# A change to a kernel

A Trainium2 kernel in Tile. Each change is traced through the code before it is run; then its result is given, and at the end why.

## The inputs

From the reference program:

~~~python
kernel_name = 'mk_gnn_resnorm_d2_gnn_r16_d9120f'
def setup_inputs(seed: int=0):
    np.random.seed(seed)
    _w = jnp.asarray
    def _rec_inputs():
        import jax
        import jax.numpy as jnp
        _gk = jax.random.key(seed)
        x = -0.0003713 + 1 * jax.random.normal(jax.random.fold_in(_gk, 1), (6250, 256), jnp.float32)
        src = jax.random.randint(jax.random.fold_in(_gk, 2), (100000,), 0, 6250, jnp.int32)
        dst = jnp.minimum((6250 * jax.random.uniform(jax.random.fold_in(_gk, 3), (100000,)) ** 2.0).astype(jnp.int32), 99999)
        _o = jnp.argsort(dst, stable=True)
        src = src[_o]
        dst = dst[_o]
        edge_type_8 = jax.random.randint(jax.random.fold_in(_gk, 12), (100000,), 0, 8, jnp.int32)
        return (x, src, dst, edge_type_8)
    x, src, dst, edge_type_8 = _rec_inputs()
    def _L0_gnn_setup():
        import jax, jax.numpy as jnp
        import numpy as np
        N, E, D, R, L = (3125, 15625, 256, 8, 3)
        key = jax.random.key(seed)
        k = jax.random.split(key, 7)
        scale = 1.0 / np.sqrt(D)
        x = jax.random.normal(k[0], (N, D), dtype=jnp.float32)
        edge_index = jax.random.randint(k[1], (2, E), 0, N, dtype=jnp.int64)
        edge_type = jax.random.randint(k[2], (E,), 0, R, dtype=jnp.int64)
        W_rel = jax.random.normal(k[3], (L, R, D, D), dtype=jnp.float32) * scale
        W_root = jax.random.normal(k[4], (L, D, D), dtype=jnp.float32) * scale
        bias = jax.random.normal(k[5], (L, D), dtype=jnp.float32) * 0.02
        return {'x': x, 'edge_index': edge_index, 'edge_type': edge_type, 'W_rel': W_rel, 'W_root': W_root, 'bias': bias}
    _L0_gnn_all = _L0_gnn_setup()
    _L0_gnn_in = {k: v for k, v in _L0_gnn_all.items() if k in ('W_rel', 'W_root', 'bias')}
    del _L0_gnn_all
    def _L1_gnn_setup():
        import jax, jax.numpy as jnp
        import numpy as np
        N, IN_CH, HEADS, OUT_CH, E = (3125, 256, 4, 64, 50000)
        key = jax.random.key(seed)
        k1, k2, k3, k4, k5 = jax.random.split(key, 5)
        x = jax.random.normal(k1, (N, IN_CH), dtype=jnp.float32)
        edge_index = jax.random.randint(k2, (2, E), 0, N, dtype=jnp.int64)
        bw = float(np.sqrt(6.0 / (IN_CH + HEADS * OUT_CH)))
        ba = float(np.sqrt(6.0 / (HEADS + OUT_CH)))
        weight = jax.random.uniform(k3, (IN_CH, HEADS * OUT_CH), jnp.float32, -bw, bw)
        attn_l = jax.random.uniform(k4, (HEADS, OUT_CH), jnp.float32, -ba, ba)
        attn_r = jax.random.uniform(k5, (HEADS, OUT_CH), jnp.float32, -ba, ba)
        return {'x': x, 'edge_index': edge_index, 'weight': weight, 'attn_l': attn_l, 'attn_r': attn_r}
    _L1_gnn_all = _L1_gnn_setup()
    _L1_gnn_in = {k: v for k, v in _L1_gnn_all.items() if k in ('weight', 'attn_l', 'attn_r')}
    del _L1_gnn_all
    return {'x': x, 'src': src, 'dst': dst, 'edge_type_8': edge_type_8, 'L0_gnn_W_rel': _L0_gnn_in['W_rel'], 'L0_gnn_W_root': _L0_gnn_in['W_root'], 'L0_gnn_bias': _L0_gnn_in['bias'], 'L1_gnn_weight': _L1_gnn_in['weight'], 'L1_gnn_attn_l': _L1_gnn_in['attn_l'], 'L1_gnn_attn_r': _L1_gnn_in['attn_r']}
~~~

## The kernel

This version passes the check below. Parts that the changes do not touch are left out, as marked.

~~~python
import math
from contextlib import ExitStack
from itertools import chain
import concourse.bass as bass
import concourse.tile as tile
from concourse import bass_isa, mybir
from concourse.bass import ds
from concourse.masks import make_identity
from concourse._compat import with_exitstack
F32 = mybir.dt.float32
I32 = mybir.dt.int32
BF16 = mybir.dt.bfloat16
F32R = mybir.dt.float32r
U8 = mybir.dt.uint8
F16 = mybir.dt.float16
AF = mybir.ActivationFunctionType
ALU = mybir.AluOpType
AX = mybir.AxisListType
PSUM = bass.MemoryType.PSUM
SP = mybir.EngineType.SP
DRAM = bass.MemoryType.DRAM
DVE = mybir.EngineType.DVE
P = 128
EPS = 1e-5
GT = 4
NS = (4, 3)
PAD = 32
MARGIN = 800
CHUNK = 64
HOTS = (128, 192, 192)
FIRST = 32
SELS = 6
LOWS = 3
NEAR = 450
DB = 32
PREP_AT = 151
PIECE = 6
WB = 32
STEP, SLACK, HOT_US, DENSE_US, TURN_US = 5.0, 3.0, 1.9, 0.432, 0.45
AHEAD = 4
ALL, BOTH, HEAD, HEAVY, MID, END = (0, 1, 2), (1, 2), (0,), (0, 3), (1,), (2,)
LEAD = 10
CALM = 8
BEFORE = 6
GWIN = 256
GK = 8
GCW = 512
class Plan:
    def __init__(self, N, E, R):
        self.N, self.E = N, E
        self.NT = (N + P - 1) // P
        self.T = (E + P - 1) // P
        self.CH = (self.T + P - 1) // P
        self.W = []
        for c in range(self.CH * P // WB):
            f = min(1.0, (c + 1) * WB * P / E)
            step = 2.0 * N * f / E
            self.W.append(min(PAD, math.ceil(P * step + 5 * math.sqrt(P) * step + 2)))
        self.WMAX = max(self.W)
        self.THS = [self.skipped(h) for h in HOTS]
        self.TH = min(self.THS)
        self.base = min(HOTS) // P * P
        self.bands = []
        for c in range(max(HOTS) // CHUNK):
            a, b = (E * math.sqrt(n * CHUNK / N) for n in (c, c + 1))
            self.bands.append((max(0, math.floor((a - NEAR - P) / P)),
                               math.ceil((b + NEAR + P) / P)))
        self.TC = self.bands[-1][1]
        self.K1 = self.TC + -self.TC % GT
        mid = (self.T + self.TH) // 2
        self.TM = min(range(mid - 16, mid + 16),
                      key=lambda t: (len(self.shared(t)), abs(t - mid)))
    def reach(self, tiles):
        return {j for t in tiles for j in range(self.touched(t)[0], self.touched(t)[1] + 1)}
    def shared(self, tm):
        return self.reach(range(self.TH, tm)) & self.reach(range(tm, self.T))
    def skipped(self, hot):
        t = 0
        while self.hot_high(t) < hot - 0.01:
            t += 1
        return t - t % GT
    def order(self, th):
# ... lines 83 to 87 left out
        for i, g in enumerate(b):
            while k < len(a) and k * n <= i * len(a):
# ... lines 90 to 120 left out
    attn_r: bass.AP,
    out: bass.AP,
):
    nc = tc.nc
    N, D = x.shape
    E = src.shape[0]
    L, R = w_rel.shape[0], w_rel.shape[1]
    H, DH = attn_l.shape
    KC = D // P
    pl = Plan(N, E, R)
    NT, T, CH, WMAX = pl.NT, pl.T, pl.CH, pl.WMAX
    LAST = N - (NT - 1) * P
    assert R * WMAX * KC <= 512 and E >= NT * P and NT <= P and NT % GT <= 1
    const = ctx.enter_context(tc.tile_pool(name="const", bufs=1))
    dram = ctx.enter_context(tc.tile_pool(name="dram", bufs=1, space=DRAM))
    xs = [x] + [dram.tile([N, D], F32, name=f"x{l}") for l in range(1, L)]
    xb = [dram.tile([N, 3 * D], BF16, name="xb0")] + [dram.tile([N + 1, 3 * D], BF16, name=f"xb{l}") for l in range(1, L)]
    flag = const.tile([1, 1], I32, name="flag")
    fast(tc, const, pl, x, xs, xb, src, dst, edge_type, w_rel, w_root, bias, weight,
         attn_l, attn_r, out, flag)
    bad = nc.values_load(flag[0:1, 0:1], min_val=0, max_val=6 * T)
    with tc.If(bad > 0):
        general(tc, x, src, dst, edge_type, w_rel, w_root, bias, weight, attn_l, attn_r, out)
def fast(tc, const, pl, x, xs, xb, src, dst, edge_type, w_rel, w_root, bias, weight,
         attn_l, attn_r, out, flag):
    nc = tc.nc
    N, D = x.shape
    E = src.shape[0]
    L, R = w_rel.shape[0], w_rel.shape[1]
    H, DH = attn_l.shape
    KC = D // P
    NT, T, CH, WMAX = pl.NT, pl.T, pl.CH, pl.WMAX
    KR = KC * R
    with ExitStack() as top:
        tab = top.enter_context(tc.tile_pool(name="tab", bufs=1))
        ident = tab.tile([P, P], F32, name="ident")
        idx = tab.tile([P, CH * P], I32, name="idx")
        key = tab.tile([P, CH * P], BF16, name="key")
        pos = tab.tile([1, CH * P], I32, name="pos")
        iota_p = tab.tile([P, 1], F32, name="iota_p")
        eps = tab.tile([P, 1], F32, name="eps")
        bias_b = tab.tile([P, L, D], F32, name="bias_b")
        w1x = tab.tile([P, KC, D + 2 * H], F32, name="w1x")
        altab = tab.tile([P, NT, H], F32, name="altab")
        al3 = tab.tile([P, 3, NT, H], BF16, name="al3")
        ga = tab.tile([P, NT, H], F32, name="ga")
        hif = tab.tile([P, NT], F32, name="hif")
        dt = tab.tile([P, NT], F32, name="dt")
        yT0 = tab.tile([P, KC, P], F32, name="yT0")
        A = tab.tile([P, NT, CHUNK * R], U8, name="A")
        psi = top.enter_context(tc.tile_pool(name="psi", bufs=1, space=PSUM))
        iota = psi.tile([P, max(R * WMAX, NT * R)], F32, name="iota")
        hd = tab.tile([P, pl.TC], F32, name="hd")
        key1 = tab.tile([P, pl.K1 - pl.THS[-1]], BF16, name="key1")
        first = [t for _, g in pl.order(pl.THS[-1])[:BEFORE] for t in g]
        away = {t: n for n, t in enumerate(sorted(first))}
        idx1 = tab.tile([P, len(away)], I32, name="idx1")
        rel1 = tab.tile([P, len(away)], F32, name="rel1")
        iota16 = tab.tile([P, NT * R], F16, name="iota16")
        dram = top.enter_context(tc.tile_pool(name="lanes", bufs=1, space=DRAM))
        lane = dram.tile([NT * P], I32, name="lane")
        edges = dram.tile([2 * P * P], I32, name="edges")
        cnts = [dram.tile([P, NT * CHUNK * R], U8, name=f"cnts{c}")
                for c in range(max(HOTS) // CHUNK)]
        with tc.tile_pool(name="ps_p", bufs=2, space=PSUM) as ps_p:
            tables(tc, pl, ps_p, src, dst, edge_type, ident, idx, key, pos, iota, iota_p,
                   lane, edges, hd, key1, iota16, hif, dt, flag, R, H)
        y = dram.tile([NT * P, D], F32, name="y")
        with ExitStack() as s:
            wp = s.enter_context(tc.tile_pool(name="wp", bufs=1))
            sp = s.enter_context(tc.tile_pool(name="sp", bufs=1))
            xp = s.enter_context(tc.tile_pool(name="xp", bufs=3))
            hp = s.enter_context(tc.tile_pool(name="hp", bufs=1))
            ps_w = s.enter_context(tc.tile_pool(name="ps_w", bufs=6, space=PSUM))
            ps_d = s.enter_context(tc.tile_pool(name="ps_d", bufs=1, space=PSUM))
            mp = s.enter_context(tc.tile_pool(name="mp", bufs=7))
            op = s.enter_context(tc.tile_pool(name="op", bufs=AHEAD + 2))
            S = [sp.tile([P, KR, n * P + PAD], F32, name=f"S{f}") for f, n in enumerate(NS)]
            keep = {}
            hold = {j: sp.tile([P, D], F32, name=f"hold{j}") for j in sorted(pl.shared(pl.TM))}
            nc.vector.memset(eps, EPS)
            for t in S:
                nc.scalar.memzero(t)
            nc.sync.dma_start(bias_b, bias.rearrange("l d -> (l d)").partition_broadcast(P))
            fold_weights(tc, mp, w1x, weight, attn_l, attn_r)
            def load_w(l):
                q = nc.sync if l else nc.scalar
                wr = wp.tile([P, KC, R, D], F32, name="wr")
                wo = wp.tile([P, KC, D], F32, name="wo")
                for k in range(KC):
                    q.dma_start(
                        wr[:, k], w_rel[l, :, k * P:(k + 1) * P, :].rearrange("r p e -> p r e"))
                    q.dma_start(wo[:, k], w_root[l, k * P:(k + 1) * P, :])
                return wr, wo
            with tc.manual_schedule():
                keep.update(
                    tick=[0], moved=[pl.T, pl.TM], want=[HEAD], job=[], stored=[set() for _ in range(L)],
                    left=[h // CHUNK * KC * ((NT + GT - 1) // GT) for h in HOTS],
                    cleared=[[] for _ in range(L)], summed=[[] for _ in range(L)])
                for l in range(L):
                    groups = pl.order(pl.THS[l])
                    ready = {}
                    for i, (f, g) in enumerate(groups):
                        for j in pl.reach(g):
                            ready[f, j] = i
                    assert (1, 0) not in ready
                    ready[1, 0] = max(ready[1, 3] + 6, ready[1, 1] - 12 + 4 * (l == 0))
                    opn = layer(
                        tc, pl, l, l == L - 1, groups, ready, S, hold, A, hd, key1, edges, cnts, flag,
                        idx, key, pos, iota, iota16, ident, load_w, bias_b, x, xs, xb, eps, w1x, altab, y,
                        (al3, ga, hif, yT0, lane, dst, iota_p), (away, idx1, rel1), keep,
                        mp, op, xp, hp, ps_w, ps_d, H)
        with tc.manual_schedule():
            attention(tc, pl, opn, A, al3, ga, hif, dt, yT0, iota, ident, eps, w1x, altab, y, out, H)
def tables(tc, pl, ps_t, src, dst, edge_type, ident, idx, key, pos, iota, iota_p, lane, edges, hd,
           key1, iota16, hif, dt, flag, R, H):
    nc = tc.nc
    E, NT, T, CH, WMAX = pl.E, pl.NT, pl.T, pl.CH, pl.WMAX
    TF = E // P
    with tc.tile_pool(name="prep", bufs=1) as prep:
        make_identity(nc, ident)
        row = prep.tile([P, iota.shape[1]], F32, name="row")
        nc.gpsimd.iota(row, pattern=[[1, iota.shape[1]]], base=0, channel_multiplier=0,
                       allow_small_or_imprecise_dtypes=True)
        nc.gpsimd.iota(iota_p, pattern=[[0, 1]], base=0, channel_multiplier=1,
                       allow_small_or_imprecise_dtypes=True)
        tn = prep.tile([P, CH], F32, name="tn")
        nc.gpsimd.iota(tn, pattern=[[P, CH]], base=0, channel_multiplier=1,
                       allow_small_or_imprecise_dtypes=True)
        nc.scalar.copy(iota, row)
        nc.scalar.copy(iota16, row[:, :NT * R])
        raw, flt = [], []
        for i, (a, eng) in enumerate(((src, nc.sync), (dst, nc.scalar), (edge_type, nc.sync))):
            r = prep.tile([P, CH, P], I32, name=f"raw{i}")
            nc.vector.memset(r[:, CH - 1], 0)
            n = TF - (CH - 1) * P
            if n:
                eng.dma_start(r[:n, CH - 1],
                              a[(CH - 1) * P * P:TF * P].rearrange("(p k) -> p k", k=P))
            if TF < T:
                eng.dma_start(r[n:n + 1, CH - 1], a[E - P:E].unsqueeze(0))
            if CH > 1:
                for c0, c1 in ((CH - 2, CH - 1), (0, CH - 2)):
                    if c1 > c0:
                        eng.dma_start(r[:, c0:c1], a[c0 * P * P:c1 * P * P].rearrange(
                            "(c p k) -> p c k", p=P, k=P))
            raw.append(r)
            flt.append(prep.tile([P, CH, P], F32, name=f"flt{i}"))
        sf, df, tf = flt
        parts = [(max(0, CH - 2), CH)]
        while parts[-1][0]:
            parts.append((max(0, parts[-1][0] - 4), parts[-1][0]))
        def turned(o, f, c0, c1):
            pt = ps_t.tile([P, 4 * P], F32, name="pt")
            for c in range(c0, c1):
                nc.tensor.transpose(pt[:, (c - c0) * P:(c - c0 + 1) * P], f[:, c], ident)
            nc.vector.tensor_copy(o[:, c0 * P:c1 * P], pt[:, :(c1 - c0) * P])
        for c0, c1 in parts:
            nc.vector.tensor_copy(sf[:, c0:c1], raw[0][:, c0:c1])
            turned(idx, sf, c0, c1)
        wm = prep.tile([P, CH], F32, name="wm")
        for b, w in enumerate(pl.W):
            p0 = b * WB % P
            nc.vector.memset(wm[p0:p0 + WB, b * WB // P:b * WB // P + 1], float(w - 1))
        wn = prep.tile([P, CH], F32, name="wn")
        nc.vector.tensor_scalar(wn, wm, 1.0, None, op0=ALU.add)
        lim = float(pl.N) / float(E) ** 2
        most = prep.tile([P, CH], F32, name="most")
        nc.vector.tensor_scalar(most, tn, float(P), float(P + MARGIN), op0=ALU.mult, op1=ALU.add)
        nc.vector.tensor_tensor(most, most, most, ALU.mult)
        nc.vector.tensor_scalar(most, most, lim, float(P - 1), op0=ALU.mult, op1=ALU.max)
        nc.vector.tensor_tensor(most, most, wm, ALU.subtract)
        least = prep.tile([P, CH], F32, name="least")
        nc.vector.tensor_scalar(least, tn, float(P), float(-MARGIN), op0=ALU.mult, op1=ALU.add)
        nc.vector.tensor_scalar(least, least, 0.0, None, op0=ALU.max)
        nc.vector.tensor_tensor(least, least, least, ALU.mult)
        nc.vector.tensor_scalar(least, least, lim, -1.0, op0=ALU.mult, op1=ALU.add)
        nc.vector.tensor_scalar(least, least, 0.0, None, op0=ALU.max)
        lo = prep.tile([P, CH], F32, name="lo")
        lo2 = prep.tile([P, CH], F32, name="lo2")
# ... lines 301 to 305 left out
        at = prep.tile([P, CH], F32, name="at")
        def remainder(o, c0, c1, n):
            nc.vector.tensor_copy(o, at[:, c0:c1])
            for k in range(1, (NT - 1) // n + 1):
                nc.vector.tensor_scalar(qt[:, c0:c1], at[:, c0:c1], float(k * n * P),
# ... lines 311 to 326 left out
        for c0, c1 in parts:
            nc.vector.tensor_copy(df[:, c0:c1], raw[1][:, c0:c1])
            nc.scalar.copy(tf[:, c0:c1], raw[2][:, c0:c1])
# ... lines 330 to 338 left out
            nc.vector.tensor_tensor(at[:, c0:c1], lo2[:, c0:c1], least[:, c0:c1], ALU.max)
            nc.vector.tensor_tensor(at[:, c0:c1], at[:, c0:c1], most[:, c0:c1], ALU.min)
# ... lines 341 to 385 left out
        nc.vector.scalar_tensor_tensor(pk, pl_f, float(R), pk, op0=ALU.mult, op1=ALU.add)
        nc.vector.tensor_scalar(pk, pk, 131071.0, None, op0=ALU.min)
        nc.vector.scalar_tensor_tensor(pk, pk, float(P), lane_f, op0=ALU.mult, op1=ALU.add)
# ... lines 389 to 440 left out
        t = mp.tile([P, GT, 3 * D], BF16, name="msg").rearrange("p q d -> p (q d)").bitcast(
            F32)[:, :GT * D].rearrange("p (q d) -> p q d", d=D)
# ... lines 443 to 449 left out
def layer(tc, pl, l, final, groups, ready, S, hold, A, hd, key1, edges, cnts, flag, idx, key, pos, iota,
          iota16, ident, load_w, bias_b, x, xs, xb, eps, w1x, altab, y, att, apart, keep, mp, op, xp, hp, ps_w, ps_d, H):
    nc = tc.nc
    N, D = x.shape
    KC = D // P
    R = S[0].shape[1] // KC
    NT = pl.NT
# ... lines 457 to 464 left out
    def split(i):
        return l > 0 or i >= FIRST
# ... lines 467 to 472 left out
    def onehot(i, groups=groups, TH=TH, HOT=HOT, ahead=False):
        g = groups[i][1]
        w = R * pl.W[g[0] // WB]
        if ahead or split(i):
            oh = op.tile([P, GT, R * pl.WMAX], BF16, name="oh")
        else:
            n = GT * R * pl.WMAX
# ... lines 480 to 483 left out
        nc.vector.tensor_tensor(
            oh[:, :len(g), :w], iota[:, :w].unsqueeze(1).to_broadcast([P, len(g), w]),
            kk.unsqueeze(2).to_broadcast([P, len(g), w]), ALU.is_equal)
        return oh
    def places(i):
# ... lines 489 to 493 left out
    def gather(i):
        g = groups[i][1]
        msg = mp.tile([P, GT, 3 * D], BF16, name="msg")
        assert l or built or not split(i)
# ... lines 498 to 500 left out
        for q, t in enumerate(g):
# ... lines 502 to 506 left out
            assert not l or t >= keep["moved"][groups[i][0]]
# ... lines 508 to 523 left out
    def sources(i, groups=groups):
# ... lines 525 to 528 left out
        nc.vector.tensor_tensor(
            so[:, :len(g)], iota[:, :P].unsqueeze(1).to_broadcast([P, len(g), P]),
            rel1[:, a:a + len(g)].unsqueeze(2).to_broadcast([P, len(g), P]), ALU.is_equal)
        return so
    def matrices(i, so, oh, groups=groups):
# ... lines 534 to 536 left out
        for q in range(0, len(g), 2):
            pb = ps_w.tile([P, 512], F32, name="pw")
# ... lines 539 to 543 left out
            nc.scalar.copy(m[:, :n * w], pb[:, :n * w])
            res += [m[:, u * w:(u + 1) * w] for u in range(n)]
        return res
    def windows(i, msg, oh):
# ... lines 548 to 553 left out
        for n, (q, t) in enumerate(reversed(list(enumerate(g)))):
            if n % nb == 0:
                pb = ps_w.tile([P, 512], F32, name="pw")
            pw = pb[:, (n % nb) * KC * w:(n % nb + 1) * KC * w]
            for k in range(KC):
                parts = 3 if split(i) else 1
                for c in range(parts):
                    o = c * D + k * P
                    nc.tensor.matmul(pw[:, k * w:(k + 1) * w], msg[:, q, o:o + P],
                                     oh[:, q, :w], start=(c == 0),
                                     stop=(c == parts - 1 and ms is None))
# ... lines 565 to 570 left out
    def add(i, wins, vals):
# ... lines 572 to 574 left out
        for q, t, pw in wins:
# ... lines 576 to 579 left out
            for j in done[f][-n:] + going[f]:
                assert j > b or j == 0 < a
# ... lines 582 to 584 left out
            for h, j in ready:
                assert (h != f or j <= b or j in done[f]
# ... lines 587 to 601 left out
    def turn(t, xT=None):
        pt = ps_w.tile([P, 512], F32, name="pw")
# ... lines 604 to 607 left out
        nc.scalar.copy(xT.rearrange("p k n -> p (k n)"), pt[:, :D])
# ... lines 609 to 615 left out
    def cols(f, j):
        at = (j % NS[f]) * P
        return S[f][:, :, at:at + P]
# ... lines 619 to 644 left out
    def finish(f, j, pd):
# ... lines 646 to 651 left out
        if not final:
            hb = xp.tile([P, 3, D], BF16, name="hb", tag="yt", bufs=2)
            h = xp.tile([P, D], F32, name="h", bufs=2)
            rest = xp.tile([P, D], F32, name="hr", tag="xres", bufs=2)
            nc.vector.tensor_tensor(h, pd[:, :D], bias_b[:, l], ALU.add)
            nc.scalar.activation(hb[:, 0], h, AF.Relu)
            nc.scalar.activation(h, h, AF.Relu)
            yield
            nc.vector.tensor_tensor(rest, h, hb[:, 0], ALU.subtract)
            nc.scalar.copy(hb[:, 1], rest)
            nc.sync.dma_start(xs[l + 1][j * P:j * P + n, :], h[:n])
            keep["stored"][l].add(j)
            yield
            nc.vector.tensor_tensor(hb[:, 2], rest, hb[:, 1], ALU.subtract)
            o = N - P + 1 if j == 1 else max(0, j - 1) * P
            nc.sync.dma_start(xb[l + 1][o:o + n, :], hb[:n].rearrange("p c d -> p (c d)"))
            if j == 1:
                keep["one"] = hb
            return
        z = xp.tile([P, D], F32, name="h", bufs=2)
        nc.vector.tensor_tensor(z, pd[:, :D], bias_b[:, l], ALU.add)
        nc.vector.scalar_tensor_tensor(z, z, 0.0, xres.pop(j), op0=ALU.max, op1=ALU.add)
        st = xp.tile([P, 6], F32, name="st")
        mv = xp.tile([P, 2], F32, name="mv")
        rs = xp.tile([P, 1], F32, name="rs")
        nc.vector.bn_stats(st, z)
        nc.vector.bn_aggr(mv, st)
        nc.scalar.activation(rs, mv[:, 1:2], AF.Sqrt, bias=eps)
        yield
        nc.vector.reciprocal(rs, rs)
        yt = xp.tile([P, D], F32, name="yt", tag="yt", bufs=2)
        nc.vector.tensor_scalar(yt, z, mv[:, 0:1], rs, op0=ALU.subtract, op1=ALU.mult)
        nc.sync.dma_start(y[j * P:(j + 1) * P, :], yt)
        log.append((step[0], (j, yt)))
    def logits(j, yt):
        if j == 0:
            turn(yt, yT0)
            return
        yT = turn(yt)
        yield
        yield
        pt = ps_w.tile([P, 512], F32, name="pw")
        for k in range(KC):
            nc.tensor.matmul(pt[:, :H], yT[:, k], w1x[:, k, D + H:D + 2 * H],
                             start=(k == 0), stop=(k == KC - 1))
        yield
        if prepared:
            opn.append(j)
        nc.vector.tensor_copy(altab[:, j], pt[:, :H])
    def buffer(k, dtype, cols):
        return hp.tile([P, cols], dtype, name=f"u{k}", tag=f"u{k}")
    def build():
        B = 2
        xr = buffer(0, F32, 1024)
        rest = buffer(1, F32, 1024)
        parts = buffer(2, BF16, 4096)
        blocks = [(j, min(B, NT - j)) for j in range(0, NT, B)]
        assert LAST == P or NT % B == 1
        def place(m):
            j, g = blocks[m]
            o = m % 2 * B * D
            n = min(N - j * P, g * P) // g
            return (slice(j * P, j * P + n * g), n, g,
                    xr[:n, o:o + g * D], rest[:n, o:o + g * D],
                    parts[:n, 3 * o:3 * (o + g * D)].rearrange("p (t c d) -> p t c d", c=3, d=D))
        def load(m):
            rs, n, g, v, _, _ = place(m)
            nc.sync.dma_start(v.rearrange("p (t d) -> p t d", d=D),
                              table[rs, :].rearrange("(p t) d -> p t d", t=g))
        load(0)
        yield HEAD
        for m in range(len(blocks)):
            if m + 1 < len(blocks):
                load(m + 1)
            rs, n, g, v, w, z = place(m)
            v, w = (a.rearrange("p (t d) -> p t d", d=D) for a in (v, w))
            nc.scalar.copy(z[:, :, 0], v)
            yield MID
            nc.vector.tensor_tensor(w, v, z[:, :, 0], ALU.subtract)
            nc.scalar.copy(z[:, :, 1], w)
            yield END
            nc.vector.tensor_tensor(z[:, :, 2], w, z[:, :, 1], ALU.subtract)
            nc.sync.dma_start(xb[0][rs, :].rearrange("(p t) e -> p t e", t=g),
                              z.rearrange("p t c d -> p t (c d)"))
            yield HEAD
    def lists():
        M = CHUNK + 1
        CUT = 20
        room = hp.tile([P, 4096], BF16, name="u3", tag="u3")
        ints = room[:, 2 * CUT * M:2 * CUT * M + 4 * P].bitcast(I32)
        at = 2 * CUT * M + 4 * P
        hs = [room[0:1, at + 2 * i * M:at + 2 * (i + 1) * M].bitcast(I32) for i in range(3)]
        at += 6 * M + -6 * M % 4
        space, most = (room[0:1, at + 2 * i * CHUNK:at + 2 * (i + 1) * CHUNK].bitcast(F32)
                       for i in range(2))
        at += 4 * CHUNK
        sums = room[0:1, at:at + 2 * M].bitcast(F32)
        one = hp.tile([P, 1], BF16, name="one")
        wrong = hp.tile([1, 2], F32, name="wrong")
        more = hp.tile([P, P], I32, name="more")
        nc.vector.memset(one, 1.0)
        nc.vector.memset(ints, 0)
        nc.vector.memset(more, 0)
        for t in xb[1:]:
            nc.sync.dma_start(t[N - P:N - P + 1, :].rearrange("o (c d) -> (o c) d", c=3),
                              more[0:3].bitcast(BF16))
        keep["ints"] = [ints, more, more]
        chunks = range(max(HOTS) // CHUNK)
        for chunk in chunks:
            LO, HI = pl.bands[chunk]
            for t0 in range(LO, HI, CUT):
# ... lines 763 to 765 left out
                nc.vector.tensor_tensor(
                    c, iota[:, chunk * CHUNK:chunk * CHUNK + M].unsqueeze(1).to_broadcast([P, t1 - t0, M]),
                    hd[:, t0:t1].unsqueeze(2).to_broadcast([P, t1 - t0, M]), ALU.is_gt)
                yield
                pc = ps_w.tile([P, 512], F32, name="pw")
# ... lines 771 to 784 left out
            nc.vector.tensor_tensor(space, sums[:, 1:M], sums[:, :CHUNK], ALU.subtract)
            nc.vector.tensor_tensor(space, space, most, ALU.is_gt)
            nc.vector.tensor_scalar(hs[chunk], sums, float(LO * P), None, op0=ALU.add)
            nc.vector.tensor_reduce(wrong[:, 0:1], space, AX.X, ALU.add)
# ... lines 789 to 822 left out
    def placed(chunk):
        nodes = range(chunk * CHUNK, (chunk + 1) * CHUNK)
        rows_ = {n: pl.rows_of(n) for n in nodes}
        place, at = {}, CHUNK if chunk == 2 else 0
        for n in nodes:
            if at < P < at + rows_[n]:
                at = P
            for i in range(rows_[n]):
                place[n, i] = at + i
            at += rows_[n]
        assert at <= (2 * P if chunk == 0 else chunk * CHUNK)
        return rows_, place
    def pause(k):
        until = tick[0] + k
        while tick[0] < until:
            yield HEAD
    def count(chunk, pace=BOTH):
# ... lines 840 to 842 left out
        G = 1 if chunk else 2
        while keep.get("listed", -1) < chunk:
            yield HEAD
        yield from pause(3)
        ef = buffer(0, F32, G * P)
        nc.vector.tensor_copy(ef, keep["ints"][chunk])
        yield from pause(1)
        pt = ps_w.tile([P, 512], F32, name="pw")
# ... lines 851 to 853 left out
        kk = buffer(1, F32, 4 * G * P)
# ... lines 855 to 874 left out
        for m in range(len(pairs) + SELS - 2):
            if m < len(pairs):
                n, i = pairs[m]
                q = place[n, i]
                if (q // LOW) not in lows:
                    lows[q // LOW] = low_of(len(lows))
                    b = q // LOW * LOW
                    nc.vector.tensor_tensor(
                        lows[q // LOW], iota[:, :P].unsqueeze(1).to_broadcast([P, LOW, P]),
                        lanes[:, b:b + LOW].unsqueeze(2).to_broadcast([P, LOW, P]), ALU.is_equal)
                oh = sel_of(m)
                nc.vector.tensor_scalar(oh, iota16, float(512 * n), keys[:, q:q + 1],
                                        op0=ALU.add, op1=ALU.is_equal)
                made.append((n, i, lows[q // LOW][:, q % LOW], oh))
            if m >= SELS - 2:
                n, i, low, oh = made.pop(0)
                if i == 0:
                    pc = ps_w.tile([P, 512], F32, name="pw")
                nc.tensor.matmul(pc[:, :NT * R], low, oh, start=(i == 0), stop=(i == rows_[n] - 1))
                if i == rows_[n] - 1:
                    c = n - nodes[0]
                    nc.scalar.copy(A[:, :, c * R:(c + 1) * R],
# ... lines 897 to 912 left out
        pc = ps_w.tile([P, 512], F32, name="pw")
# ... lines 914 to 916 left out
    def products(l):
        B = GT
        C = CHUNK * R
        assert C == 512
        cs = range(HOTS[l] // CHUNK)
        table = xs[l]
        loads = [range(a, min(a + B, NT)) for a in range(0, NT, B)][::-1]
# ... lines 924 to 927 left out
        at = len(cs) * 4 * KC * C
        kept = [room[:, at + i * len(cs) * B * C:at + (i + 1) * len(cs) * B * C] for i in range(2)]
        ts, cns, tops = {}, {}, {}
        def load_counts(m):
            js = loads[m]
            for c in cs:
                nc.sync.dma_start(kept[m % 2][:, c * B * C:c * B * C + len(js) * C],
# ... lines 935 to 937 left out
        def load(m):
            js = loads[m]
            assert stored(m)
            keep["loaded"] = tick[0]
            t = ts[m] = mp.tile([P, GT, 3 * D], BF16, name="msg").rearrange(
                "p q d -> p (q d)").bitcast(F32)[:, :B * D].rearrange("p (q d) -> p q d", d=D)
# ... lines 944 to 947 left out
            if full:
                assert full in (1, GT)
                nc.sync.dma_start(t[:, :full], table[js[0] * P:(js[0] + full) * P, :].rearrange(
                    "(p t) d -> p t d", p=P))
        def split_rows(m):
# ... lines 953 to 955 left out
            top, rest = tops[m] = buffer(0, F32R, B * D), buffer(1, F32R, B * D)
            nc.scalar.copy(top[:, :g * D], t[:, :g].rearrange("p t d -> p (t d)"))
            return lambda: nc.vector.tensor_tensor(rest[:, :g * D], t[:, :g].rearrange("p t d -> p (t d)"),
                                    top[:, :g * D], ALU.subtract)
        def cast(n):
            m, c = units[n]
            g = len(loads[m])
            cn = cns[n] = buffer(2 + n % 2, F32R, B * C)
            nc.scalar.copy(cn[:, :g * C], kept[m % 2][:, c * B * C:c * B * C + g * C])
        def multiply(n, k):
            m, c = units[n]
            ph = ps_w.tile([P, 512], F32, name="pw")
# ... lines 968 to 984 left out
        while not stored(0):
            yield HEAD
        load(0)
        yield from pause(3)
# ... lines 989 to 991 left out
        for n, (m, c) in enumerate(units):
# ... lines 993 to 1005 left out
            if c == len(cs) - 2 and more:
                while not stored(m + 1):
# ... lines 1008 to 1018 left out
        while not {3, 4} <= set(keep["cleared"][l]):
            yield HEAD
        for c in cs:
            j, at = divmod(c * CHUNK, P)
            for k in range(KC):
                o = cols(1, j)[:, k * R:(k + 1) * R, at:at + CHUNK]
# ... lines 1025 to 1030 left out
    def prepare():
# ... lines 1032 to 1034 left out
        B = 4
        parts = [range(a, min(a + B, NT)) for a in range(0, NT, B)]
        ints = {}
        for m in range(len(parts) + 2):
            todo = []
            if 0 <= m - 1 < len(parts):
                js = parts[m - 1]
                e = slice(js[0] * P, (js[-1] + 1) * P)
                t = ints.pop(m - 1)
                for k, o in enumerate((low, high)):
                    nc.vector.tensor_scalar(o[:, e], t[:, k * B * P:k * B * P + len(js) * P],
                                            iota_p, None, op0=ALU.is_equal)
            if m < len(parts):
                js = parts[m]
                ints[m] = buffer(0, I32, GT * D)
                e = slice(js[0] * P, (js[-1] + 1) * P)
                for k, a in enumerate((lane, dst)):
                    nc.sync.dma_start(ints[m][:, k * B * P:k * B * P + len(js) * P],
                                      a[e].partition_broadcast(P))
            if m >= 2:
                js = parts[m - 2]
                t = buffer(1, F32, GT * D)
                mask = t[:, :len(js) * NT].rearrange("p (a b) -> p a b", b=NT)
                nc.vector.tensor_tensor(
                    mask, iota[:, :NT].unsqueeze(1).to_broadcast([P, len(js), NT]),
                    hif[:, js[0]:js[-1] + 1].unsqueeze(2).to_broadcast([P, len(js), NT]),
                    ALU.is_equal)
                for j0 in range(js[0], js[-1] + 1, 2):
                    n = min(2, js[-1] + 1 - j0)
                    pb = ps_w.tile([P, 512], F32, name="pw")
                    for u in range(n):
                        for c in range(3):
                            nc.tensor.matmul(
                                pb[:, u * NT * H:(u + 1) * NT * H],
                                low[:, (j0 + u) * P:(j0 + u + 1) * P],
                                al3[:, c].rearrange("p j h -> p (j h)"),
                                start=(c == 0), stop=(c == 2))
                    todo.append((j0, n, pb))
            yield
            for j0, n, pb in todo:
                sel = t[:, B * NT:B * NT + n * NT * H].rearrange("p (a j h) -> p a j h", a=n, h=H)
                nc.vector.tensor_tensor(
                    sel, pb[:, :n * NT * H].rearrange("p (a j h) -> p a j h", a=n, h=H),
                    mask[:, j0 - js[0]:j0 - js[0] + n].unsqueeze(3).to_broadcast([P, n, NT, H]),
                    ALU.mult)
                nc.vector.tensor_reduce(ga[:, j0:j0 + n], sel.rearrange("p a j h -> p a h j"),
                                        AX.X, ALU.add)
            yield
    last = {}
    for (f, j), i in ready.items():
        if f == 0 or j not in late:
            last[j] = (i, f)
    fetch = {}
    for j, (i, f) in last.items():
        fetch.setdefault(max(0, i - 5), []).append(j)
    early = {}
    for j, (i, f) in last.items():
        early.setdefault(max(0, i - 2), []).append(j)
    held, turned, xTs = {}, [], {}
    ohs, sos, mats = keep.pop("next", None) or ([], {}, {})
    ohs += [onehot(i) for i in range(len(ohs), min(AHEAD, NG))]
    fin, log = [], []
    def jobs():
        yield from build()
        built.append(True)
        while tick[0] < FIRST:
            yield HEAD
        for m in range(len(xs)):
            for c in range(HOTS[m - 1] // CHUNK if m else 0, HOTS[m] // CHUNK):
                yield from count(c)
            yield from products(m)
        while True:
            yield ()
    def light():
        waits = keep.get("loaded")
        return (spent[0] < STEP * step[0] + SLACK or late_hot()
                or waits is not None and tick[0] - waits >= 3)
    def late_hot():
        return left[l] * 1.2 > last_step - step[0]
    def work(place, free=False):
        if step[0] >= NG - CALM and not final or partial(step[0]):
            return
        if place in want[0] and (want[0] != HEAVY or free or light()):
            n = sum(left)
            want[0] = next(job)
            if sum(left) < n:
                spent[0] += HOT_US
    def length(i):
        g = groups[i][1]
        w = R * pl.W[g[0] // WB] / 2400
        return len(g) * KC * (3 * max(0.026, w) * (1 + partial(i)) if split(i) else 4 * w)
    want, step, spent = keep["want"], [0], [12.0 if l else 0.0]
    keep["layer"], keep["late"] = l, late_hot
    last_step = ready[1, 0] - 6 - 4 * (l == 0)
    built = []
    if l == 0:
        keep["job"].append(jobs())
        keep["side"] = lists()
    job = keep["job"][0]
    prep = prepare() if final else iter(())
    if final:
        nc.vector.memset(altab, 0.0)
    closing = []
    def close():
        for c in closing[:]:
            if next(c, True):
                closing.remove(c)
    for i in range(NG + 5):
        ahead = i >= PREP_AT
        assert not final or not ahead or summed
        if ahead:
            next(prep, None)
        step[0] = i
        tick[0] += 1
        if l or i >= 4:
            next(keep["side"], None)
        spent[0] = max(spent[0], STEP * i)
        if l == 0 and keep.get("apart") or l == 1 and i > 1:
            for k in range(2):
                a = (pl.TM, pl.THS[-1])[k]
                if l == 0:
                    a = max(a, min(t for f, g in groups[:i] for t in g if f == k))
                b = keep["moved"][k]
                if b - a >= 64 or l and b > a:
                    keep["moved"][k] = max(a, b - 64)
                    rearranged(list(range(keep["moved"][k], b)))
                    break
        work(0)
        for j in sorted(fetch.get(i, []), reverse=True):
            held[j] = load_rows(j)
        if i < NG:
            msg = gather(i)
            vals = places(i)
        if i == NG - 3 and not final:
            g, h = pl.order(pl.THS[l + 1]), HOTS[l + 1]
            o = [onehot(n, g, pl.THS[l + 1], h, True) for n in range(2)]
            keep["next"] = o, {n: sources(n, g) for n in range(2)}, {}
        if i == NG - 2 and not final:
            o, so, m = keep["next"]
            m[0] = matrices(0, so.pop(0), o[0], pl.order(pl.THS[l + 1]))
        for f, j, pd in fin:
            closing.append(finish(f, j, pd))
        for _ in range(1 if i < NG else 3):
            close()
        if i + AHEAD < NG:
            ohs.append(onehot(i + AHEAD))
        if partial(i + 2):
            sos[i + 2] = sources(i + 2)
        for j, yt in [t for k, t in log if k <= i - 2]:
            closing.append(logits(j, yt))
            next(closing[-1], None)
        log = [(k, t) for k, t in log if k > i - 2]
        for f, j, pd in fin:
            clear(f, j)
        fin.clear()
        if i == 1 and l:
            weights.append(load_w(l))
        if i < NG:
            wins = windows(i, msg, ohs.pop(0))
            spent[0] += length(i)
            if partial(i + 1):
                mats[i + 1] = matrices(i + 1, sos.pop(i + 1), ohs[0])
        work(1)
        n = PIECE * max(1, len(turned)) if i < (NG if final else ready[1, 2]) else KC * (R + 1)
        while turned and n > 0:
            spent[0] += DENSE_US
            if next(turned[0], False) is False:
# ... lines 1202 to 1209 left out
        if ahead:
            next(prep, None)
# ... lines 1212 to 1214 left out
        for f, j in sorted((k for k, r in ready.items() if r == i), key=lambda k: -k[1]):
            fold(f, j)
            kept = f == 1 and j in late
            assert summed or f == 0 or j > 1
            turned.append(dense(f, j, None if kept else xTs.pop(j)))
    assert not (turned or fin or log or held or xTs or closing)
    assert summed and (not final or next(job) == ()) and next(prep, 0) == 0
# ... lines 1222 to 1234 left out
def store(nc, out, o, j0, g):
    N = out.shape[0]
    NT = (N + P - 1) // P
# ... lines 1238 to 1263 left out
def attention(tc, pl, opn, A, al3, ga, hif, dt, yT0, iota, ident, eps, w1x, altab, y, out, H):
    nc = tc.nc
    NT = pl.NT
# ... lines 1267 to 1271 left out
    assert HD == P
    G = min(7, 512 // ((NL + 1) * 3 * H))
    with ExitStack() as s:
        q1 = s.enter_context(tc.tile_pool(name="q1", bufs=1))
        q2 = s.enter_context(tc.tile_pool(name="q2", bufs=2))
        q3 = s.enter_context(tc.tile_pool(name="q3", bufs=4))
        ps_1 = s.enter_context(tc.tile_pool(name="ps_1", bufs=2, space=PSUM))
        ps_2 = s.enter_context(tc.tile_pool(name="ps_2", bufs=2, space=PSUM))
        ps_3 = s.enter_context(tc.tile_pool(name="ps_3", bufs=2, space=PSUM))
        low, high = halves(A)
        parts = [range(a, min(a + G, NT)) for a in range(0, NT, G)]
        parts = parts[1:-1] + parts[:1] + parts[-1:]
# ... lines 1284 to 1288 left out
        ygs = {c: rows_of(parts[c]) for c in range(3)}
        ohd = q1.tile([P, NT, DB], F32, name="ohd")
        nc.vector.tensor_tensor(ohd, iota[:, :DB].unsqueeze(1).to_broadcast([P, NT, DB]),
# ... lines 1292 to 1298 left out
        for k in range(KC):
            nc.scalar.copy(
# ... lines 1301 to 1307 left out
        assert opn[0] == 0
# ... lines 1309 to 1321 left out
        nc.scalar.copy(xt, pz[:, :DH])
# ... lines 1323 to 1325 left out
        C = NL * 3 * H
        for js in parts:
# ... lines 1328 to 1351 left out
        for c, js in enumerate(parts):
# ... lines 1353 to 1356 left out
        def weighted(js):
            g = len(js)
            bt = q2.tile([P, G, P], F32, name="bt")
            for u0 in range(0, g, 4):
# ... lines 1361 to 1365 left out
                nc.scalar.copy(bt[:, u0:u0 + n].rearrange("p n q -> p (n q)"), pb[:, :n * P])
# ... lines 1367 to 1406 left out
        n = len(parts)
        pos = {0: weighted(parts[0])}
        prev = None
        for c in range(n + 1):
            if c + 1 < n:
                pos[c + 1] = weighted(parts[c + 1])
            if c < n:
                z = summed(parts[c], pos.pop(c), ygs.pop(c))
                if c + 3 < n:
                    ygs[c + 3] = rows_of(parts[c + 3])
# ... lines 1417 to 1419 left out
            if c < n:
                mv = measured(parts[c], z)
            if prev:
                normed(js, pz_, rs_, nb)
            prev = (parts[c], z, mv, rooted(parts[c], mv)) if c < n else None
def general(tc, x, src, dst, edge_type, w_rel, w_root, bias, weight, attn_l, attn_r, out):
    nc = tc.nc
    N, D = x.shape
    E = src.shape[0]
    L, R = w_rel.shape[0], w_rel.shape[1]
    H, DH = attn_l.shape
    KC = D // P
    NT = (N + P - 1) // P
    NP = NT * P
# ... lines 1434 to 1437 left out
    assert TP * GK == E - NFB * EB
    LAST = N - (NT - 1) * P
    AW = NP + GWIN
    TW = D + H
    CW = GCW
    with ExitStack() as ctx:
        const = ctx.enter_context(tc.tile_pool(name="gconst", bufs=1))
        dram = ctx.enter_context(tc.tile_pool(name="gdram", bufs=1, space=DRAM))
        ident = const.tile([P, P], F32, name="gident")
        make_identity(nc, ident)
        iota = const.tile([P, GWIN], F32, name="giota")
        nc.gpsimd.iota(iota, pattern=[[1, GWIN]], base=0, channel_multiplier=0,
# ... lines 1450 to 1456 left out
        tab = dram.tile([N, TW], F32, name="gtab")
        tab_l = dram.tile([N, H], F32, name="gtab_l")
        agg_pool = ctx.enter_context(tc.tile_pool(name="aggp", bufs=1))
# ... lines 1460 to 1470 left out
        with ExitStack() as s:
            idxp = s.enter_context(tc.tile_pool(name="gidxp", bufs=1))
            wp = s.enter_context(tc.tile_pool(name="gw", bufs=1))
            p2 = s.enter_context(tc.tile_pool(name="gp2", bufs=2))
            ps_t = s.enter_context(tc.tile_pool(name="gps_t", bufs=2, space=PSUM))
            ps_m = s.enter_context(tc.tile_pool(name="gps_m", bufs=3, space=PSUM))
            ps_w = s.enter_context(tc.tile_pool(name="gps_w", bufs=2, space=PSUM))
# ... lines 1478 to 1488 left out
            with tc.tile_pool(name="gprep", bufs=1) as prep:
# ... lines 1490 to 1557 left out
            def edges():
                with tc.For_i(0, NB) as b:
# ... lines 1560 to 1571 left out
                    with tc.For_i(0, more + 1) as i:
                        at = nc.s_assert_within(lo + i * GWIN, 0, NP - 1)
                        oh = p2.tile([P, GK, GWIN], F32, name="goh")
                        nc.vector.tensor_tensor(
                            oh, iota.unsqueeze(1).to_broadcast([P, GK, GWIN]),
                            rb.unsqueeze(2).to_broadcast([P, GK, GWIN]), ALU.is_equal)
                        pw = ps_w.tile([P, KC, GWIN], F32, name="gpw")
# ... lines 1579 to 1582 left out
                        nc.vector.tensor_tensor(agg[:, :, ds(at, GWIN)], agg[:, :, ds(at, GWIN)],
# ... lines 1584 to 1594 left out
        hold = ctx.enter_context(tc.tile_pool(name="ghold", bufs=1))
        q1 = ctx.enter_context(tc.tile_pool(name="gq1", bufs=1))
        q2 = ctx.enter_context(tc.tile_pool(name="gq2", bufs=2))
        ps_a = ctx.enter_context(tc.tile_pool(name="gps_a", bufs=2, space=PSUM))
# ... lines 1599 to 1616 left out
        for j in range(NT):
# ... lines 1618 to 1634 left out
            nc.scalar.copy(yT, py)
# ... lines 1636 to 1639 left out
            nc.scalar.copy(tb[:, :D], px)
# ... lines 1641 to 1647 left out
            nc.sync.dma_start(tab[j * P:j * P + rows, :], tb[:rows])
            nc.sync.dma_start(tab_l[j * P:j * P + rows, :], al[:rows])
        for j in range(NT):
            gx = q2.tile([P, 1, TW], F32, name="ggx")
            ga = q2.tile([P, 1, H], F32, name="gga")
            nc.gpsimd.indirect_dma_start(
                out=gx[:, 0, :], out_offset=None, in_=tab,
# ... lines 1655 to 1677 left out
def kernel(**inputs):
    import numpy as _np
    import concourse.bacc as _bacc
    from concourse.bass_utils import run_bass_kernel_spmd as _run
# ... lines 1682 to 1695 left out
~~~

## The check

Each version is built for the chip and then run in the instruction-level simulator with its race detector on. The run must end, and the outputs must be finite and agree with the reference within bounds. A version can fail by a data race, a semaphore race, a deadlock, NaN or inf, wrong values, a read of memory that it has not written, or a refusal by the build. The simulator fills memory that was never written with NaN and refuses most reads of bytes that still belong to an earlier tile. Tile gives a tile its slot at its first write; tiles of one tag take their slots in the order in which the code first writes them, while other ready work may be reordered; a deadlock over slots is found when the kernel is built. The race detector takes semaphore waits and drains, with what follows from them, as order. Queue order serves between TensorE's matmuls and transposes, except in the row-tile case below; on another engine it does not order a compute instruction's write after an earlier compute instruction's read, whatever the distance. It also counts as data races, when nothing orders them, two engines on one PSUM bank and 32-partition quadrant, reads included; two matmuls from different row tiles of one tiling mode into one bank and quadrant; and two Pool instructions in which different Q7 cores both read or both write the same 16 partitions, the cores being counted from each operand's start partition. A wait on an engine's compute instruction covers its earlier compute instructions. Most reads of SBUF or PSUM bytes last written under another tensor's name are refused, padding included.

## Change 1, to the kernel above

~~~diff
--- before.py
+++ after.py
@@ -28,7 +28,7 @@
 MARGIN = 800
 CHUNK = 64
 HOTS = (128, 192, 192)
-FIRST = 32
+FIRST = 20
 SELS = 6
 LOWS = 3
 NEAR = 450
@@ -700,12 +700,12 @@
         nc.vector.tensor_copy(altab[:, j], pt[:, :H])
     def buffer(k, dtype, cols):
         return hp.tile([P, cols], dtype, name=f"u{k}", tag=f"u{k}")
-    def build():
+    def build(half):
         B = 2
         xr = buffer(0, F32, 1024)
         rest = buffer(1, F32, 1024)
-        parts = buffer(2, BF16, 4096)
-        blocks = [(j, min(B, NT - j)) for j in range(0, NT, B)]
+        parts = buffer(2 + half, BF16, 4096)
+        blocks = [(j, min(B, NT - j)) for j in range(0, NT, B)][half::2]
         assert LAST == P or NT % B == 1
         def place(m):
             j, g = blocks[m]
@@ -1095,7 +1095,12 @@
     ohs += [onehot(i) for i in range(len(ohs), min(AHEAD, NG))]
     fin, log = [], []
     def jobs():
-        yield from build()
+        halves_ = [build(0), build(1)]
+        while halves_:
+            places = [next(h, None) for h in halves_]
+            halves_ = [h for h, at in zip(halves_, places) if at]
+            if halves_:
+                yield next(at for at in places if at)
         built.append(True)
         while tick[0] < FIRST:
             yield HEAD
@@ -1146,7 +1151,7 @@
             next(prep, None)
         step[0] = i
         tick[0] += 1
-        if l or i >= 4:
+        if l or built:
             next(keep["side"], None)
         spent[0] = max(spent[0], STEP * i)
         if l == 0 and keep.get("apart") or l == 1 and i > 1:
~~~

### Trace

**Step 1. The diff, hunk by hunk.**
- `FIRST = 32` becomes 20. It sets when `split(i)` turns true in layer 0, and the tick at which `jobs()` goes on from the build to the counts.
- `build()` becomes `build(half)`. `xr` and `rest` still come from `buffer(0, ...)` and `buffer(1, ...)`, that is tags `u0` and `u1`. `parts` comes from `buffer(2 + half, ...)`, tag `u2` or `u3`. The block list becomes `[half::2]`.
- `jobs()` runs `build(0)` and `build(1)` in lockstep instead of one `build()`.
- `if l or i >= 4` becomes `if l or built`, which delays `lists()`. That generator takes `room` under tag `u3`.

**Step 2. Does the build finish before step 20?**
N = 6250 gives NT = 49. With B = 2 there are 25 blocks: 13 for half 0 (j = 0, 4, ..., 48) and 12 for half 1 (j = 2, 6, ..., 46). Each block yields MID, END, HEAD after one opening HEAD. If each of the three places of a step is served once, a block takes about one step, so the build ends near step 13 or 14. The guard `assert l or built or not split(i)` asks for `built` at step 20. The third `work` call is in left-out lines, but the old version needed about 25 or 26 steps against 32 in the same way, so the new limit leaves similar room.

**Step 3. Does the lockstep loop handle the ends?**
Opening trip: both yield HEAD, `places = [(0,), (0,)]`, and `yield next(at for at in places if at)` yields HEAD. All three tuples are non-empty, hence truthy. Middle trips: both halves are at the same phase. Last trips: half 1 returns None after its 12th block and is dropped by the `zip` filter while half 0 yields MID, and half 0 then goes on alone. When half 0 returns None the list is empty, nothing is yielded, and `built.append(True)` runs. No empty generator expression is reached.

**Step 4. Are all rows of `xb[0]` still covered?**
`[0::2]` and `[1::2]` partition the 25 blocks. The last block (48, 1) has index 24, so it falls to half 0 at m = 12, with offset `o = 12 % 2 * 512 = 0`, g = 1, and n = min(6250 - 6144, 128) = 106. The row set is unchanged.

**Step 5. Does `parts` of half 1 collide with `room` of `lists()`?**
Both are 4096 BF16 under `u3`. `lists()` is only started by `next(keep["side"], None)` once `built` is non-empty. By then the code has issued every access to half 1's `parts`, so its release can come before `room`'s first write. The new gate closes this one. `count` still waits on `keep.get("listed", -1) < chunk`, so a later start of `lists()` only holds it back; the exact number of yields in `lists()` is partly left out.

**Step 6. Who owns `u0` while both halves run?**
`buffer` returns `hp.tile([P, cols], dtype, name=f"u{k}", tag=f"u{k}")`, and the pool is `hp = ... tile_pool(name="hp", bufs=1)`. One tag has one slot. Each generator executes its own `xr = buffer(0, F32, 1024)`, so there are two tiles, xr-0 and xr-1, on that slot. They are not aliases of one tile.

By hand, the first `next(job)`:
- `next(build(0))`: `load(0)` DMAs block j = 0 into xr-0 columns 0 to 511. This first write gives xr-0 the `u0` slot.
- `next(build(1))`: `load(0)` DMAs block j = 2 into xr-1 columns 0 to 511. This is xr-1's first write, so it needs the `u0` slot, which is free only after the last access to xr-0.

The second `next(job)`:
- half 0, m = 0: `load(1)` writes xr-0 columns 512 to 1023 for block j = 4, then `nc.scalar.copy(z[:, :, 0], v)` reads xr-0.
- half 1 does the same on xr-1.

A middle trip, m = 6: half 0 loads its m = 7 block into xr-0 while half 1 loads its own into xr-1. Last: m = 12 of half 0 still reads xr-0 in `nc.vector.tensor_tensor(w, v, z[:, :, 0], ALU.subtract)`. So xr-0's last access stands about twelve trips after xr-1's first write.

**Step 7. Could one slot serve both by waiting?**
Both loads are `nc.sync.dma_start`, on the SP queue. In code order, xr-1's load stands ahead of xr-0's `load(1)`. It must wait for the release of xr-0, which depends on xr-0's later loads and on the ScalarE and VectorE reads of them. Those loads stand behind the waiting one on the same queue. The Trainium skill's DMA page states that the semaphore wait happens on the issuing sequencer before dispatch, so SP cannot pass it. This is a cycle: xr-1's load waits for xr-0's release, and that waits for loads behind xr-1's load.

**Step 8. Could reordering break the cycle?**
If the scheduler were free to push xr-1's load behind all of half 0, the halves would run one after the other without a cycle. These lines stand inside `with tc.manual_schedule():`, and the code places every yield by hand to fix the order. With the written order kept, nothing moves xr-0's remaining loads ahead. The exact freedom under that context is not printed, and it is the one way out.

**Step 9. The same question for `u1`.**
`rest` of half 0 is first written by the MID-to-END `tensor_tensor(w, v, ...)` on VectorE, and half 1's `rest` by the same line just after. Half 0 writes its `rest` again for m = 1 later. With one slot the same cycle arises on VectorE's in-order queue, so `u0` is not alone. `parts` is spared because its tags differ.

**Step 10. Weighing.**
The coverage of rows, the pacing and the `u3` hand-over hold on the printed lines. The fault is two interleaved tiles on each of the one-slot tags `u0` and `u1`. The first met is xr-1's first load, in the first call of the job. A slot that is never released is a deadlock found when the kernel is built, ahead of any simulated read or race. The forecast is a deadlock, with a small chance that reordering serialises the halves.

Verdict before the run: it deadlocks (chance of passing: 5 in 100).

### Result

The version deadlocked.

~~~text
DeadlockException: Deadlock detected!
Tile u0_561 (needed by I-564, InstDMACopy from kernel.py::719) is waiting for a slot of tag 'u0' (without tag= or offset=, a tile's tag is its name) of pool 'hp' (bufs=1); all of that tag's slots are held by u0_557.
Tile pw_716 (needed by I-717, InstMatmult from kernel.py::562) is waiting for a slot of tag 'pw' (without tag= or offset=, a tile's tag is its name) of pool 'ps_w' (bufs=6); all of that tag's slots are held by pw_616, pw_621, pw_665, pw_668, pw_671, pw_674.
Tile msg_1098 (needed by I-1101, InstDMACopy from kernel.py::508) is waiting for a slot of tag 'msg' (without tag= or offset=, a tile's tag is its name) of pool 'mp' (bufs=7); all of that tag's slots are held by msg_1028, msg_693, msg_742, msg_800, msg_849, msg_902, msg_960.
If the tiles on a line above must be live at the same time, raise bufs= for their tag or give some of them another tag.
  line 1697, in kernel: with tile.TileContext(nc) as tc:
~~~

## Trying a fix

Step 6 found it, with the queue cycle of step 7: `u0_561` is half 1's `xr`, whose load at line 719 waits for the single `u0` slot of pool `hp`, held by `u0_557`, half 0's `xr`. Step 9's `u1` conflict is repaired too; the `pw` and `msg` lines are likely consequences.

~~~diff
--- before.py
+++ after.py
@@ -703,7 +703,7 @@
     def build(half):
         B = 2
-        xr = buffer(0, F32, 1024)
-        rest = buffer(1, F32, 1024)
+        xr = buffer(half, F32, 1024)
         parts = buffer(2 + half, BF16, 4096)
+        rest = parts[:, 6 * B * D:8 * B * D].bitcast(F32)
         blocks = [(j, min(B, NT - j)) for j in range(0, NT, B)][half::2]
         assert LAST == P or NT % B == 1
@@ -713,5 +713,5 @@
             n = min(N - j * P, g * P) // g
             return (slice(j * P, j * P + n * g), n, g,
-                    xr[:n, o:o + g * D], rest[:n, o:o + g * D],
+                    xr[:n, o:o + g * D], rest[:n, :g * D],
                     parts[:n, 3 * o:3 * (o + g * D)].rearrange("p (t c d) -> p t c d", c=3, d=D))
         def load(m):
~~~

Each half now owns one of `u0` and `u1` for `xr` and one of `u2` and `u3` for `parts`. The pieces use 3072 of 4096 BF16 columns; the last 1024 hold 512 F32 for `rest`, so no space is added. A single `rest` is safe because the next block's write follows the last reads in code order and Tile adds waits. The risk left is the later start of `lists()`, whose pacing is partly unprinted. Chance of passing: 80 in 100.

The patched version passed the check.

The pass confirms that with `xr` and `rest` separate for each half, the build orders both halves, and the later start of `lists()` still meets the check; the patched version was not run on a chip. The patch cures the fault for the check and keeps the change whole. It gives up the two alternating halves of `rest`, so a block's difference waits for the previous block's last reads. No run tested `FIRST = 20` or the new gate alone.

## Why change 1 failed

The deciding rule is that two tiles alive at once cannot share one slot. It comes from `bufs=1` on pool `hp`, from `buffer` making a new tile at each call, and from the settled slot rule: a tile takes its slot at its first write. Before the change one `build()` made one `xr` and one `rest`, and later users of those tags wrote first only after that generator had issued its last access.

On a chip. The build stops while the instructions are being ordered, so no program exists and nothing reaches a chip.

The trace in hindsight. The forecast was right, and step 6 decided it.

One number in step 6 is false. A trip of the `places` loop is one yield of each half, and a block takes three, so xr-0's last read, in m = 12, falls in trip 39. That is 38 trips after xr-1's first write, not "about twelve trips". The verdict does not depend on it. The block counts 13 and 12, j = 48, n = 106 and offset 0 recount correctly.

Step 7 argued from the SP queue at run time, but the stop came earlier, while the build ordered instructions. The result settles step 8's doubt: the scheduler did not serialise the halves.

Step 9's cycle on `u1` is not named in the message, and no run showed it alone; the patched version removes it together with the one on `u0`. Step 2's pacing rests on a left-out `work` call. The patched version keeps the lockstep and `FIRST = 20` and passes, so the build did finish in time for `assert l or built or not split(i)`.

To carry over. When a generator that allocates tiles is run as two interleaved copies, list each tag it takes, and check that `bufs` for that tag covers the copies alive at once; giving one of several buffers its own tag is not enough.
